# A change to a kernel

A Trainium2 kernel in raw Bass. Each change is traced through the code before it is run; then its result is given, and at the end why.

## The inputs

From the reference program:

~~~python
kernel_name = 'mk_perceiver_d2_seqx_r8_3d9806'
~~~

The reference program's inputs, by name, type and shape:

~~~text
x: float32 [32, 32, 128]
ctx_1024: float32 [32, 257, 128]
L0_attn_Wk: float32 [128, 128]
L0_attn_Wv: float32 [128, 128]
L0_attn_Wr: float32 [128, 128]
L0_attn_Wo: float32 [128, 128]
L0_attn_time_decay: float32 [128]
L0_attn_time_first: float32 [128]
L0_attn_time_mix_key: float32 [128]
L0_attn_time_mix_value: float32 [128]
L0_attn_time_mix_receptance: float32 [128]
L0_ffn_shared_up: float32 [512, 128]
L0_ffn_shared_gate: float32 [512, 128]
L0_ffn_shared_down: float32 [128, 512]
L0_ffn_routed_up: float32 [7, 512, 128]
L0_ffn_routed_gate: float32 [7, 512, 128]
L0_ffn_routed_down: float32 [7, 128, 512]
L0_ffn_router_w: float32 [7, 128]
L1_xattn_w1: float32 [128, 512]
L1_xattn_b1: float32 [512]
L1_xattn_w2: float32 [512, 128]
L1_xattn_b2: float32 [128]
L1_xattn_g1: float32 [128]
L1_xattn_beta1: float32 [128]
L1_xattn_g2: float32 [128]
L1_xattn_beta2: float32 [128]
L1_xattn_g3: float32 [128]
L1_xattn_beta3: float32 [128]
L1_attn_Wq: float32 [128, 128]
L1_attn_bq: float32 [128]
L1_attn_Wk: float32 [128, 128]
L1_attn_bk: float32 [128]
L1_attn_Wv: float32 [128, 128]
L1_attn_bv: float32 [128]
L1_attn_Wo: float32 [128, 128]
L1_attn_bo: float32 [128]
L1_attn_Whel: float32 [16, 64, 8]
L1_attn_bhel: float32 [16, 64]
L1_ffn_gate: float32 [128, 16]
L1_ffn_W1: float32 [16, 128, 256]
L1_ffn_b1: float32 [16, 256]
L1_ffn_W2: float32 [16, 256, 128]
L1_ffn_b2: float32 [16, 128]
~~~

## The kernel

This version passes the check below. Parts that the changes do not touch are left out, as marked.

~~~python
import math
from contextlib import ExitStack
import concourse.bass as bass
from concourse import mybir
F32 = mybir.dt.float32
F32R = mybir.dt.float32r
BF16 = mybir.dt.bfloat16
I32 = mybir.dt.int32
ALU = mybir.AluOpType
ACT = mybir.ActivationFunctionType
AX = mybir.AxisListType
P = 128
NSEQ, T, D = 32, 32, 128
NT = NSEQ * T // P
HT = NT // 2
HN = HT * P
SPT = P // T
SPH = SPT * HT
S = 257
# ... lines 20 to 28 left out
VECS = [("tmk", 1), ("tmv", 1), ("tmr", 1), ("td", 1), ("tf", 1), ("db1", FFD // P), ("bqE", 2), ("bkE", 2), ("bqD", 4), ("bkD", 4),
        ("b1m", NE1 * FF1 // P)]
MATS = [("Wk", D), ("Wv", D), ("Wr", D), ("Wo", D), ("router", NE0 - 1), ("dw1", FFD), ("dw2", FFD),
        ("WqE", D), ("WkE", D), ("WvT", D), ("WoT", D), ("Whel", NH // 2 * 2 * P), ("WqD", 4 * P), ("WkD", 4 * P),
        ("gate", NE1)]
ROWS = [("g1", D), ("be1", D), ("g2", D), ("be2", D), ("g3", D), ("be3", D), ("b2", D), ("bv", D), ("bo", D)]
# ... lines 35 to 46 left out
def build(nc, d):
    with ExitStack() as ctx:
# ... lines 49 to 54 left out
        bank = [turn[k][:, :] for k in range(2)] + [pair[k][:, j, :] for k in range(3) for j in range(2)]
# ... lines 56 to 64 left out
        X = sb("X", [P, NT, D])
        Y = sb("Y", [P, NT, D])
        Y2b = sb("Y2b", [P, NT * D + 8])
        Y2 = Y2b[:, 0:NT * D].rearrange("p (t h) -> p t h", t=NT)
# ... lines 69 to 76 left out
        with nc.sbuf_tensor("arena", [P, NSEQ * (S + 2 * D)], F32) as arena:
            pass
        arena_r = sb("arena_r", [P, NSEQ * (S + 2 * D)], F32R)
        zT = arena[:, 0:NSEQ * S].rearrange("p (b s) -> p b s", s=S)
        z = arena[:, NSEQ * S:NSEQ * (S + 2 * D)].rearrange("p (b c h) -> p b c h", c=2, h=D)
        zlast = sb("zlast", [SPT, NT, D])
        work = sb("work", [P, 18 * HN + 8])
# ... lines 84 to 89 left out
        wraw = sb("wraw", [P, W0C])
        wh = [sb(f"wh{k}", [P, W0C], F32R) for k in range(2)]
        wl = [sb(f"wl{k}", [P, W0C], F32R) for k in range(2)]
        xch = [sb(f"xch{k}", [P, HN], F32R) for k in range(2)]
        xcl = [sb(f"xcl{k}", [P, HN], F32R) for k in range(2)]
        ph = [sb(f"ph{k}", [P, HN], F32R) for k in range(2)]
        pl = [sb(f"pl{k}", [P, HN], F32R) for k in range(2)]
        def slot(k, n=1):
            return work[:, k * HN:(k + n) * HN]
        def vcol(name, k=0, n=1):
            return vec[:, VEC_AT[name][0] + k:VEC_AT[name][0] + k + n]
        def mcol(name, k=0, n=None):
            a, w = MAT_AT[name]
            return mat[:, a + k:a + k + (w if n is None else n)]
# ... lines 104 to 109 left out
        def yt(h):
            return YT[:, h * HN:(h + 1) * HN]
        def blk(ap, i):
            return ap[:, i * P:(i + 1) * P]
# ... lines 114 to 118 left out
        rmix = lambda h, g: slot(3 * h + g)
        rexp = lambda h, k: slot(6 + 4 * h + k)
        mo, tdt = slot(15), slot(16)
        later = lambda v: v.rearrange("p (b t) -> p b t", t=T)[:, :, 1:T]
        first = lambda v: v.rearrange("p (b t) -> p b t", t=T)[:, :, 0:1]
        run = [work[:, 17 * HN:18 * HN + 1], Y2b[:, 0:HN + 1], Y2b[:, HN + 2:2 * HN + 3]]
        rw = lambda h: rexp(h, 0)
        xc = slot(0)
        act_out, prod = [slot(1), slot(2)], [slot(3), slot(4), slot(9), slot(10)]
        moe_copy = lambda h: slot(5 + h)
        g3f = work[0:3 * NE1, 7 * HN:9 * HN]
        sprob, spT, smask = (lambda h: slot(11 + h)), (lambda h: slot(13 + h)), (lambda h: slot(15 + h))
        hid = lambda h: slot(4 * h, 4)
        HEL = [(u // 4, u % 4) for u in range(8)]
        aslot = lambda k: arena[:, k * HN:(k + 1) * HN]
        rot = lambda n: aslot(n % 8)
        dot_q, dot_k = (lambda u: aslot(8 + u % 2)), (lambda u, k: aslot(10 + 2 * k + u % 2))
        rslot = lambda k: arena_r[:, k * HN:(k + 1) * HN]
        qe_h, qe_l = (lambda h, w: rslot(22 + 4 * h + 2 * w)), (lambda h, w: rslot(23 + 4 * h + 2 * w))
        sq = lambda m: slot(4 + 2 * (m % 2), 2)
        n2 = lambda m: slot(8 + m % 2)
# ... lines 140 to 147 stand in the diff
            r, c = (0, k) if k < 12 else (32, k - 12)
            return blk(bias_at[c // 4], c % 4), ones[:, 8 * r:8 * r + 256]
        def own_banks(rows):
            return pair[2][rows, :, :].rearrange("p j (i k t) -> p j i k t", i=2, k=2)[:, :, :, :, rows]
        def own_scores(u, p, rows):
# ... lines 153 to 164 left out
        feat_ready = sem("feat_ready")
# ... lines 166 to 171 left out
        m_logits, m_shift, m_exp, m_parts, m_gT, m_g3 = (
            sem("m_" + n) for n in ("logits", "shift", "exp", "parts", "gT", "g3"))
# ... lines 174 to 176 left out
        h_e, h_eh, h_ec, h_hel, h_sq, h_n2, h_inv, h_norm, h_d, h_dq, h_dk, h_v, h_vb = (
            sem("h_" + n) for n in ("e", "eh", "ec", "hel", "sq", "n2", "inv", "norm", "d", "dq", "dk", "v", "vb"))
        h_s, h_sxa, h_sxd, h_sub, h_exp, h_sum, h_et, h_ets, h_pv, h_o, h_out, h_x = (
# ... lines 180 to 191 left out
        ph4 = [b[:, 0:HN] for b in ph] + [b[:, W1C:W1C + HN] for b in wh]
        pl4 = [b[:, 0:HN] for b in pl] + [b[:, W1C:W1C + HN] for b in wl]
# ... lines 194 to 201 left out
        def _(sp):
            xv = d["x"].rearrange("(t p) h -> p t h", p=P)
            sp.dma_start(X[:, :, :], xv).then_inc(x_loaded, 16)
# ... lines 205 to 213 left out
            for k, (w, cols, n) in enumerate(((d["w0"], W0C, NE0), (d["w1"], W1C, NE1 // 2))):
                m = moe[k]
                if k == 1:
                    sp.wait_ge(moe[0]["wsplit"], NE0 * WCH0)
                    sp.dma_start(wraw[0:34, :], d["hbias"]).then_inc(bias_loaded, 16)
                    sp.wait_ge(h_pv, len(HEL))
                sp.dma_start(wraw[:, 0:cols], w[0]).then_inc(m["wload"], 16)
                with sp.Fori(1, n) as e:
                    sp.wait_ge(m["wsplit"], (WCH0, WCH1)[k] * e)
                    sp.dma_start(wraw[:, 0:cols], w[bass.ds(e, 1), :, :].rearrange("e p n -> p (e n)"))\
                        .then_inc(m["wload"], 16)
            ov = d["out"].rearrange("(t p) h -> p t h", p=P)
            for h in range(2):
                sp.wait_ge(moe[1]["x"], h + 1)
                sp.dma_start(ov[:, h * HT:(h + 1) * HT, :], X[:, h * HT:(h + 1) * HT, :]).then_inc(stored, 16)
            sp.wait_ge(stored, 32)
        @block.tensor
        def _(pe):
            turns = [0]
            def turn4(src):
                n = turns[0]
                turns[0] += 1
                pe.wait_ge(tok_ready, n + 1)
                if n >= 2:
                    pe.wait_ge(feat_ready, n - 1)
                for i in range(HT):
                    last = pe.transpose(blk(bank[n % 2], i), src(i), ident)
                last.then_inc(tr_done, 1)
                return n + 1
# ... lines 243 to 308 left out
            def moe0():
                m = moe[0]
                def spread(expert, un, g):
# ... lines 312 to 314 left out
                    pe.matmul(bank[h], selb[:, bass.ds(expert, 1)].to_broadcast([P, P]),
                              g3b[:, h * HN:(h + 1) * HN], start=True, stop=True).then_inc(m["gbc"], 1)
# ... lines 317 to 340 left out
                for h in range(2):
                    pe.matmul(acc[h], zerob[:, :], g3b[:, h * HN:(h + 1) * HN], start=True, stop=False)
# ... lines 343 to 355 left out
            def moe1():
# ... lines 357 to 359 left out
                for h in range(2):
                    pe.matmul(acc[h], mb2[:, :], g3f[:, h * HN:(h + 1) * HN], start=True, stop=False)
                pe.sem_inc(m["down"], FREE1["down"])
                def up(i, q):
                    k, h, f = STEPS1[q % len(STEPS1)]
                    base, expert = len(STEPS1) * i, 4 * i + q // (2 * NF1)
                    cols = slice(h * HN, (h + 1) * HN)
# ... lines 367 to 374 left out
                    a = slice((k % 2) * 2 * FF1 + f * P, (k % 2) * 2 * FF1 + (f + 1) * P)
                    mm3(bank[2 + q % 4], wh[k // 2][:, a], wl[k // 2][:, a], yTh[:, cols], yTl[:, cols], True, True)\
                        .then_inc(m["mm"], 1)
                def down(i, q):
                    k, h, f = STEPS1[q]
                    pe.wait_ge(m["prod"], len(STEPS1) * i + q + 1 + FREE1["prod"])
                    c = slice((k % 2) * 2 * FF1 + FF1 + f * P, (k % 2) * 2 * FF1 + FF1 + (f + 1) * P)
# ... lines 382 to 394 left out
            for h in range(2):
                n = turn4(lambda i: Y[:, h * HT + i, :])
            pe.wait_ge(feat_ready, n)
# ... lines 398 to 400 left out
            for h in range(2):
                turn4(lambda i: Y[:, h * HT + i, :])
            pe.wait_ge(c_x, 2 * HT)
            for h in range(2):
                for g, name in enumerate(("Wk", "Wv", "Wr")):
                    pe.wait_ge(r_mix, 3 * h + g + 1)
                    pe.matmul(bank[2 + 3 * h + g], mcol(name), rmix(h, g), start=True, stop=True).then_inc(r_kvr, 1)
            for h in range(2):
                pe.wait_ge(r_rw, h + 1)
                for i in range(HT):
                    last = pe.matmul(blk(bank[2 + h], i), blk(rw(h), i), mcol("Wo"), start=True, stop=True)
                last.then_inc(r_out, 1)
            for h in range(2):
                n = turn4(lambda i: Y[:, h * HT + i, :])
            pe.wait_ge(feat_ready, n)
            route("router", NE0 - 1, 3 * NE0, 0)
            moe0()
            for h in range(2):
                n = turn4(lambda i: Y[:, h * HT + i, :])
                pe.wait_ge(feat_ready, n)
                for i in range(HT):
                    y = blk(yt(h), i)
                    last = pe.matmul(blk(bank[2 + h], i), y, y, start=True, stop=True)
                last.then_inc(a_scores, 1)
            for h in range(2):
                n = turn4(lambda i: blk(sprob(h), i))
                pe.wait_ge(feat_ready, n)
                for i in range(HT):
                    last = pe.matmul(blk(bank[6 + h], i), blk(spT(h), i), Y[:, h * HT + i, :], start=True, stop=True)
                last.then_inc(a_out, 1)
            for h in range(2):
                n = turn4(lambda i: Y2[:, h * HT + i, :])
            pe.wait_ge(feat_ready, n)
            pe.wait_ge(a_y2, 2)
            cross(1)
            for h in range(2):
                n = turn4(lambda i: Y2[:, h * HT + i, :])
                pe.wait_ge(feat_ready, n)
                if h == 0:
                    pe.wait_ge(c_x, 4 * HT)
                for f in range(FFD // P):
# ... lines 442 to 444 left out
                    pe.matmul(bank[2 + u % 2], blk(mcol("dw1"), f), yt(h), start=True, stop=True).then_inc(f_h, 1)
                pe.wait_ge(f_relu, (h + 1) * (FFD // P))
                for i in range(HT):
                    for f in range(FFD // P):
# ... lines 449 to 465 stand in the diff
                if u >= 1:
                    pe.wait_ge((h_dq, h_dk)[w], u)
# ... lines 468 to 475 stand in the diff
                    if u >= 3:
# ... lines 477 to 484 stand in the diff
                n, pr = 4 * u + 2 * w + j, 2 * g + j
                if n == 3:
                    pe.wait_ge(f_sum, 2)
                if n >= 4:
                    pe.wait_ge(h_norm, n - 3)
                cols = slice((pr // 4) * 256, (pr // 4 + 1) * 256)
                for c in range(2):
                    bias, one = hel_bias(2 * pr + c)
                    o = bank[2 + n % 4][:, c * 256:(c + 1) * 256]
                    pe.matmul(o, bias, one, start=True, stop=False)
                    last = mm3(o, whel(wh, 2 * pr + c), whel(wl, 2 * pr + c), qe_h(h, w)[:, cols], qe_l(h, w)[:, cols],
                               False, True)
                last.then_inc(h_hel, 1)
            def score(u, p):
                if p == 0:
# ... lines 500 to 505 stand in the diff
                for i in range(2):
                    cols = slice((2 * p + i) * P, (2 * p + i + 1) * P)
                    for k in range(2):
                        for n, (a, b) in enumerate(((rot(4 * u + k), rot(4 * u + 2 + k)), (dot_q(u), dot_k(u, k)))):
                            for j in range(2):
                                rows = slice(64 * j, 64 * j + 64)
# ... lines 512 to 514 left out
            def turn_weights(u):
                pe.wait_ge(h_exp, u + 1)
                pe.wait_ge(h_dq, min(u + 3, 8))
                if u >= 1:
                    pe.wait_ge(h_ets, u)
                if u == 5:
                    pe.wait_ge(feat_ready, 17)
                for i in range(HT):
                    last = pe.transpose(blk(bank[0], i), blk(ex(u), i), ident)
                last.then_inc(h_et, 1)
            def weigh_values(u):
                h, g = HEL[u]
                pe.wait_ge(h_ets, u + 1)
                pe.wait_ge(h_vb, HT * (h + 1))
# ... lines 529 to 534 stand in the diff
                    last = pe.matmul(blk(bank[1], i), blk(ets(u), i), blk(vb(h * HT + i), g), start=True, stop=True)
                last.then_inc(h_pv, 1)
            def values(t, b):
                by_slot = mcol("WvT").rearrange("p (g s x) -> p s g x", g=4, s=4)
                for s in range(4):
                    for j in range(SPT):
                        c = (t * SPT + j) * T
                        last = pe.matmul(b[32 * s:32 * s + 32, 32 * j:32 * j + 32], YT[:, c:c + T], by_slot[:, s],
                                         start=True, stop=True)
                last.then_inc(h_v, 1)
            def turn_results(h):
                pe.wait_ge(h_ets, 4 * h + 4 + (h == 0))
                turn4(lambda i: Y[:, h * HT + i, :])
            def project_out(h):
                pe.wait_ge(h_o, 4 * h + 4 + (h == 0))
                pe.wait_ge(feat_ready, 17 + 2 * h)
# ... lines 551 to 563 stand in the diff
                if u % 4 == 0 and u < len(HEL):
                    pe.wait_ge(y_lo, 3 + u // 4)
                    pe.wait_ge(h_ec, 2 + u // 2)
                if u < len(HEL):
# ... lines 568 to 591 stand in the diff
                    pe.wait_ge(h_o, 7)
                    turn4(lambda i: Y[:, i, :])
                    pe.wait_ge(feat_ready, 18)
                if u >= 2:
                    weigh_values(u - 2)
# ... lines 597 to 603 left out
            n = turn4(lambda i: Y[:, HT + i, :])
            pe.wait_ge(feat_ready, n)
# ... lines 606 to 608 left out
        def _(act):
            count = {"turn": 0, "step": 0, "norm": 0}
            def step(ins):
                count["step"] += 1
                ins.then_inc(act_step, 1)
                act.wait_ge(act_step, count["step"])
            def copy_turned(dst):
                n = count["turn"]
                count["turn"] += 1
                act.wait_ge(tr_done, n + 1)
                act.activation(dst, bank[n % 2], ACT.Copy).then_inc(feat_ready, 1)
            def inverse_std(*halves):
                hs = slice(halves[0] * HT, (halves[-1] + 1) * HT)
                count["norm"] += 1
                act.wait_ge(n_var, count["norm"])
                step(act.activation(ry[:, hs], mv[:, hs, 1], ACT.Ln, bias=eps[:, :]))
                act.activation(ry[:, hs], ry[:, hs], ACT.Exp, scale=-0.5).then_inc(n_inv, 1)
            def round_turned(h):
                act.wait_ge(feat_ready, count["turn"])
                c = slice(h * HN, (h + 1) * HN)
                act.activation(yTh[:, c], YT[:, c], ACT.Copy).then_inc(y_hi, 1)
# ... lines 630 to 633 left out
            inverse_std(0, 1)
            act.preload_act_table(ACT.Gelu_apprx_tanh)
            for h in range(2):
                copy_turned(yt(h))
# ... lines 638 to 641 left out
            inverse_std(0, 1)
            act.wait_ge(const_ready, 1)
            act.activation(tdn[:, :], vcol("td"), ACT.Exp).then_inc(r_decay, 1)
            for h in range(2):
                copy_turned(yt(h))
                act.wait_ge(feat_ready, 2 + h + 1)
                for g, name in enumerate(("tmk", "tmv", "tmr")):
                    act.activation(rmix(h, g), yt(h), ACT.Copy, scale=vcol(name)).then_inc(r_ymix, 1)
# ... lines 650 to 661 left out
            inverse_std(0, 1)
            for h in range(2):
                copy_turned(yt(h))
            for h in range(2):
                round_turned(h)
            act.wait_ge(m_shift, 1)
            act.activation(gq[:, :, 0:NE0 - 1], gq[:, :, 0:NE0 - 1], ACT.Exp).then_inc(m_exp, 1)
            def weights_hi(m, load, k, c, free):
# ... lines 670 to 672 left out
                cols = slice(c * WC, (c + 1) * WC)
                act.activation(wh[k][:, cols], wraw[:, cols], ACT.Copy).then_inc(m["whi"], 1)
# ... lines 675 to 703 left out
            inverse_std(0, 1)
            for h in range(2):
                copy_turned(yt(h))
            for h in range(2):
                act.wait_ge(a_masked, h + 1)
                for i in range(HT):
                    t = h * HT + i
                    last = act.activation(blk(sprob(h), i), blk(smask(h), i), ACT.Exp, bias=nmx[:, t:t + 1],
                                          scale=scale, accum_out=ssum[:, t:t + 1])
                last.then_inc(a_prob, 1)
            for h in range(2):
                copy_turned(spT(h))
            inverse_std(0, 1)
            for h in range(2):
                copy_turned(yt(h))
            for t in range(NT):
                act.wait_ge(c_max, t + 1)
                act.activation(cprobs(t), bank[2 + t % 2][:, 0:S], ACT.Exp, bias=nmx[:, t:t + 1], scale=scale,
                               accum_out=ssum[:, t:t + 1]).then_inc(c_probs, 1)
            inverse_std(0, 1)
            for h in range(2):
                copy_turned(yt(h))
                for f in range(FFD // P):
                    u = h * (FFD // P) + f
                    act.wait_ge(f_h, u + 1)
                    act.activation(hid(h)[:, f * HN:(f + 1) * HN], bank[2 + u % 2], ACT.Relu,
                                   bias=vcol("db1", f)).then_inc(f_relu, 1)
                    if h == 1 and f == 0:
                        inverse_std(0)
            def squares(m):
                if m >= 2:
                    act.wait_ge(h_n2, m - 1)
                for j in range(2):
                    n = 2 * m + j
                    act.wait_ge(h_hel, n + 1)
                    act.activation(sq(m)[:, j * HN:(j + 1) * HN], bank[2 + n % 4], ACT.Square).then_inc(h_sq, 1)
            def inverse(m):
                act.wait_ge(h_n2, m + 1)
                step(act.activation(n2(m), n2(m), ACT.Ln, scale=float(2 ** 20), bias=lntiny[:, :]))
                act.activation(n2(m), n2(m), ACT.Exp, scale=-0.5, bias=(cq, ck)[m % 2][:, :]).then_inc(h_inv, 1)
            def extract(u, p):
                act.wait_ge(h_s, 2 * u + p + 1)
                if u >= 2:
                    act.wait_ge(h_exp, u - 1)
                for j in (2, 3):
# ... lines 749 to 766 stand in the diff
                    act.wait_ge(h_d, 2 * u + 1)
                    if u >= 2:
                        act.wait_ge(h_s, 2 * u - 2)
                    act.activation(dot_q(u), bank[0], ACT.Identity, bias=vcol("bqD", u % 4)).then_inc(h_dq, 1)
                if u >= 2:
                    act.wait_ge(h_sub, u - 1)
                    if u >= 4:
                        act.wait_ge(h_et, u - 3)
                        act.wait_ge(h_sum, u - 3)
# ... lines 776 to 781 stand in the diff
                    act.wait_ge(h_et, u - 1)
                    if u >= 4:
                        act.wait_ge(h_pv, u - 3)
                    act.activation(ets(u - 2), bank[0], ACT.Copy).then_inc(h_ets, 1)
# ... lines 786 to 794 stand in the diff
                    extract(u - 1, 1)
                if u == 9:
                    inverse_std(0)
                    copy_turned(yt(0))
                    round_turned(0)
            copy_turned(oT(1))
            inverse_std(1)
            copy_turned(yt(1))
            round_turned(1)
# ... lines 804 to 807 left out
            def relu(i, q):
# ... lines 809 to 815 left out
                act.activation(act_out[q % 2], bank[2 + q % 4], ACT.Relu, bias=vec[:, bass.ds(at, 1)])\
# ... lines 817 to 832 left out
        def _(pool):
# ... lines 834 to 846 left out
            def y_rest(h, n):
                pool.wait_ge(y_hi, n)
                c = slice(h * HN, (h + 1) * HN)
                pool.tensor_tensor(yTl[:, c], YT[:, c], yTh[:, c].bitcast(F32), ALU.subtract).then_inc(y_lo, 1)
            def weights_lo(m, nch, load, k):
                for c in range(nch):
                    cols = slice(c * WC, (c + 1) * WC)
                    pool.wait_ge(m["whi"], nch * load + c + 1)
                    pool.tensor_tensor(wl[k][:, cols], wraw[:, cols], wh[k][:, cols].bitcast(F32), ALU.subtract)\
# ... lines 856 to 873 left out
            parts = [(wh[0][:, :], wl[0][:, :], mcol("Whel", 0, W0C)),
                     (wh[1][:, 0:HN], wl[1][:, 0:HN], mcol("Whel", W0C, HN)),
                     (xch[0][:, :], xcl[0][:, :], mcol("WqD")), (xch[1][:, :], xcl[1][:, :], mcol("WkD"))]
# ... lines 877 to 879 left out
            for hi, lo, w in parts:
                last = pool.tensor_tensor(lo, w, hi.bitcast(F32), ALU.subtract)
            last.then_inc(h_w, 1)
            def add_squares(m):
                pool.wait_ge(h_sq, 2 * m + 2)
                if m >= 2:
                    pool.wait_ge(h_norm, 2 * m - 2)
                s4 = sq(m).rearrange("p (j c m) -> p j c m", j=2, c=2)
                pool.tensor_tensor(n2(m).rearrange("p (j m) -> p j m", j=2), s4[:, :, 0], s4[:, :, 1], ALU.add)\
                    .then_inc(h_n2, 1)
# ... lines 890 to 896 stand in the diff
                pool.wait_ge(m["wload"], 16 * load + 16)
                if free is not None:
                    pool.wait_ge(m["down"], free)
                for c in range(WCH1):
                    cols = slice(c * WC, (c + 1) * WC)
                    own_wait(pool)
                    pool.tensor_copy(wh[k][:, cols], wraw[:, cols]).then_inc(m["whi"], 1)
                for c in range(WCH1):
                    cols = slice(c * WC, (c + 1) * WC)
                    pool.wait_ge(m["whi"], WCH1 * load + c + 1)
                    pool.tensor_tensor(wl[k][:, cols], wraw[:, cols], wh[k][:, cols].bitcast(F32), ALU.subtract)\
# ... lines 908 to 916 left out
        @block.vector
        def _(dve):
            count = {"step": 0, "norm": 0}
            def step(ins):
# ... lines 921 to 929 stand in the diff
                for t in ts:
# ... lines 931 to 936 stand in the diff
                dve.wait_ge(n_inv, count["norm"])
                step(dve.tensor_tensor(w, r, r, ALU.mult))
                step(dve.scalar_tensor_tensor(w, w, -0.5, v, ALU.mult, ALU.mult))
                step(dve.scalar_tensor_tensor(r, w, 1.5, r, ALU.add, ALU.mult))
                for h in halves:
                    for t in range(h * HT, (h + 1) * HT):
                        last = dve.tensor_scalar(dst[:, t, :], src[:, t, :], mv[:, t, 0:1], ry[:, t:t + 1],
                                                 ALU.subtract, ALU.mult)
                    if after is None:
                        last.then_inc(tok_ready, 1)
                    else:
                        step(last)
                        after(h)
            def along(name):
                return rcol(name).rearrange("p (a h) -> p a h", a=1).to_broadcast([P, HT, D])
            def affine(h, buf, g, b):
                v = buf[:, h * HT:(h + 1) * HT, :]
                step(dve.tensor_tensor(v, v, along(g), ALU.mult))
                return dve.tensor_tensor(v, v, along(b), ALU.add)
            def cross(call):
                def top(t):
                    dve.wait_ge(c_scores, NT * call + t + 1)
                    step(dve.tensor_reduce(nmx[:, t:t + 1], bank[2 + t % 2][:, 0:S], AX.X, ALU.max))
                    dve.tensor_scalar(nmx[:, t:t + 1], nmx[:, t:t + 1], -float(D) ** -0.5, None, ALU.mult)\
                        .then_inc(c_max, 1)
                def result(t):
                    dve.wait_ge(c_out, NT * call + t + 1)
                    o = bank[6 + t % 2]
                    if call == 0:
                        dve.tensor_tensor(X[:, t, :], o[:, 0:D], X[:, t, :], ALU.add).then_inc(c_x, 1)
                    else:
                        dve.scalar_tensor_tensor(Y2[:, t, :], o[:, 0:D], ssum[:, t:t + 1], Y2[:, t, :],
                                                 ALU.mult, ALU.add).then_inc(c_x, 1)
# ... lines 970 to 991 left out
            def softmax_router(ne, r0, call):
                dve.wait_ge(m_logits, call + 1)
                lg = bank[2][:, 0:NT * NE1].rearrange("p (t e) -> p t e", e=NE1)[:, :, 0:ne]
                step(dve.tensor_reduce(gs1[:, :], lg, AX.X, ALU.max))
                dve.tensor_tensor(gq[:, :, 0:ne], lg, over_experts(gs1, ne), ALU.subtract).then_inc(m_shift, 1)
                dve.wait_ge(m_exp, call + 1)
                step(dve.tensor_reduce(gs1[:, :], gq[:, :, 0:ne], AX.X, ALU.add))
                step(dve.reciprocal(gs1[:, :], gs1[:, :]))
                step(dve.tensor_tensor(gp[:, :, r0:r0 + ne], gq[:, :, 0:ne], over_experts(gs1, ne), ALU.mult))
            def keep_top(k, ne, r0, rev):
# ... lines 1002 to 1004 left out
                for j in range(k):
                    step(dve.tensor_reduce(gs1[:, :], qv, AX.X, ALU.max))
                    step(dve.tensor_tensor(rv, qv, over_experts(gs1, ne), ALU.is_equal))
                    step(dve.tensor_tensor(rv, rv, order, ALU.mult))
                    step(dve.tensor_reduce(gs1[:, :], rv, AX.X, ALU.max))
                    step(dve.tensor_tensor(rv, rv, over_experts(gs1, ne), ALU.is_equal))
                    step(dve.scalar_tensor_tensor(qv, rv, -2.0, qv, ALU.mult, ALU.add))
                step(dve.scalar_tensor_tensor(pv, qv, 0.0, pv, ALU.is_lt, ALU.mult))
                step(dve.tensor_reduce(gs1[:, :], pv, AX.X, ALU.add))
            def routing_parts(w, call):
# ... lines 1015 to 1017 left out
                step(dve.tensor_tensor(r, g, p3[0], ALU.subtract))
                step(dve.tensor_copy(p3[1], r))
                step(dve.tensor_tensor(r, r, p3[1], ALU.subtract))
                dve.tensor_copy(p3[2], r).then_inc(m_parts, 1)
                for h in range(2):
                    dve.wait_ge(m_gT, 2 * call + h + 1)
                    src = bank[3 + h].bitcast(BF16)[0:3 * w, 0:HN]
                    c = slice(h * HN, (h + 1) * HN)
                    if call == 1:
                        dve.tensor_copy(g3f[:, c], src)
                    dve.tensor_copy(g3b[0:3 * w, c], src).then_inc(m_g3, 1)
            def moe_end(m):
                for h in range(2):
                    dve.wait_ge(m["back"], h + 1)
                    dve.tensor_tensor(half(X, h), bank[2 + h], half(X, h), ALU.add).then_inc(m["x"], 1)
            dve.wait_ge(x_loaded, 16)
            layernorm((0, 1), X, Y)
            dve.wait_ge(con_loaded, 16)
            cross(0)
            layernorm((0, 1), X, Y)
            dve.wait_ge(const_ready, 1)
            for g, name in enumerate(("tmk", "tmv", "tmr")):
                dve.tensor_scalar(omt[:, g:g + 1], vcol(name), -1.0, 1.0, ALU.mult, ALU.add)
# ... lines 1041 to 1045 left out
            step(dve.tensor_scalar(tdt.rearrange("p (b t) -> p b t", t=T), newseq, tdn[:, :], None, ALU.add))
            for h in range(2):
                dve.wait_ge(feat_ready, 2 + h + 1)
                yv = yt(h).rearrange("p (b t) -> p b t", t=T)
                for g, name in enumerate(("tmk", "tmv", "tmr")):
                    mix = rmix(h, g).rearrange("p (b t) -> p b t", t=T)
                    dve.wait_ge(r_ymix, 3 * h + g + 1)
                    dve.scalar_tensor_tensor(mix[:, :, 1:T], yv[:, :, 0:T - 1], omt[:, g:g + 1], mix[:, :, 1:T],
                                             ALU.mult, ALU.add).then_inc(r_mix, 1)
            mx, num, den = (r[:, 1:HN + 1] for r in run)
            mxp, nump, denp = (r[:, 0:HN] for r in run)
            for h in range(2):
                K, behind, past = bank[2 + 3 * h], rexp(h, 0), rexp(h, 2)
                dve.wait_ge(r_kvr, 3 * h + 1)
                step(dve.tensor_tensor_scan(mx, tdt, K, NEG, ALU.add, ALU.max))
                dve.scalar_tensor_tensor(past, mxp, vcol("tf"), K, ALU.subtract, ALU.subtract)
                step(dve.scalar_tensor_tensor(behind, mxp, tdn[:, :], K, ALU.add, ALU.subtract))
# ... lines 1063 to 1065 left out
            for h in range(2):
# ... lines 1067 to 1071 left out
                dve.tensor_tensor_scan(num, E1S, kv, 0.0, ALU.mult, ALU.add)
                dve.tensor_tensor_scan(den, E1S, E2S, 0.0, ALU.mult, ALU.add)
                dve.wait_ge(r_exp, 3 * h + 3)
                step(dve.tensor_tensor(top, E, V, ALU.mult))
                dve.tensor_tensor(later(top), later(nump), later(top), ALU.add)
                step(dve.tensor_tensor(later(E), later(denp), later(E), ALU.add))
                dve.wait_ge(r_er, h + 1)
                step(dve.scalar_tensor_tensor(mo, rmix(h, 2), 1.0, E, ALU.add, ALU.mult))
                step(dve.reciprocal(mo, mo))
                dve.tensor_tensor(rw(h), top, mo, ALU.mult).then_inc(r_rw, 1)
            for h in range(2):
                dve.wait_ge(r_out, h + 1)
                step(dve.tensor_tensor(half(X, h), bank[2 + h], half(X, h), ALU.add))
            layernorm((0, 1), X, Y)
            softmax_router(NE0 - 1, 1, 0)
            keep_top(TOP0, NE0 - 1, 1, "rev0")
            step(dve.tensor_scalar(gs1[:, :], gs1[:, :], 1e-9, None, ALU.add))
# ... lines 1089 to 1096 left out
            def scale_input(un, g):
                dve.wait_ge(m["gbc"], g + 1)
                dve.tensor_tensor(xc, bank[un % 2], yt(un % 2), ALU.mult).then_inc(m["xcm"], 1)
            def input_lo(un, g):
                dve.wait_ge(m["xch"], g + 1)
                dve.tensor_tensor(xcl[un % 2][:, :], xc, xch[un % 2][:, :].bitcast(F32), ALU.subtract)\
# ... lines 1103 to 1120 left out
            def body0(i, last):
                for q in range(len(STEPS0)):
# ... lines 1123 to 1125 left out
                    dve.tensor_tensor(pl[q % 2][:, :], prod[q % 4], ph[q % 2][:, :].bitcast(F32), ALU.subtract)\
# ... lines 1127 to 1134 left out
            layernorm((0, 1), X, Y)
            for h in range(2):
                hs = slice(h * HT, (h + 1) * HT)
# ... lines 1138 to 1140 left out
                step(dve.tensor_tensor(s3, bank[2 + h].rearrange("p (t k) -> p t k", t=HT), causal, ALU.add))
                step(dve.tensor_reduce(nmx[:, hs], s3, AX.X, ALU.max))
                dve.tensor_scalar(nmx[:, hs], nmx[:, hs], -float(D) ** -0.5, None, ALU.mult).then_inc(a_masked, 1)
            for h in range(2):
                hs = slice(h * HT, (h + 1) * HT)
                dve.wait_ge(a_prob, h + 1)
                dve.sem_inc(tok_ready, 1)
                step(dve.reciprocal(ssum[:, hs], ssum[:, hs]))
            for h in range(2):
                dve.wait_ge(a_out, h + 1)
                for i in range(HT):
                    t = h * HT + i
                    last = dve.scalar_tensor_tensor(Y2[:, t, :], blk(bank[6 + h], i), ssum[:, t:t + 1], Y[:, t, :],
                                                    ALU.mult, ALU.add)
                last.then_inc(a_y2, 1)
            dve.wait_ge(a_y2, 2)
            layernorm((0, 1), Y2, Y2, lambda h: affine(h, Y2, "g1", "be1").then_inc(tok_ready, 1))
            dve.wait_ge(tok_ready, 12)
            cross(1)
            layernorm((0, 1), Y2, Y2, lambda h: affine(h, Y2, "g2", "be2").then_inc(tok_ready, 1))
            def stage_bias():
                dve.wait_ge(bias_loaded, 16)
                dve.wait_ge(bias_zero, 2)
                for c, b in enumerate(bias_at):
                    raw = wraw[0:34, c * HN:(c + 1) * HN]
                    step(dve.tensor_copy(b[0:34, :], raw))
# ... lines 1167 to 1173 stand in the diff
                step(dve.tensor_tensor(v, v, along("b2"), ALU.add))
                if h == 0:
                    stage_bias()
# ... lines 1177 to 1196 stand in the diff
                    dve.wait_ge(h_s, 2 * u - 2)
                bias = vcol("bkD", u % 4)
                dve.tensor_scalar(dot_k(u, 0), bank[1], bias, ccol("maskA"), ALU.add, ALU.mult)
                dve.tensor_scalar(dot_k(u, 1), bank[1], bias, ccol("maskB"), ALU.add, ALU.mult).then_inc(h_dk, 1)
            def extract(u, p):
# ... lines 1202 to 1204 left out
                for j in (0, 1):
                    rows = slice(T * j, T * j + T)
                    last = dve.tensor_copy(own_scores(u, p, rows), own_banks(rows))
                last.then_inc(h_sxd, 1)
            def normalise(m):
# ... lines 1210 to 1212 left out
                for j in range(2):
                    n = 2 * m + j
                    inv = n2(m)[:, j * 256:(j + 1) * 256].rearrange("p (b s) -> p b s", s=T // 2)
                    for c in range(2):
                        out = rot(n).rearrange("p (b c s) -> p c b s", c=2, s=T // 2)[:, c]
                        src = bank[2 + n % 4][:, c * 256:(c + 1) * 256].rearrange("p (b s) -> p b s", s=T // 2)
# ... lines 1219 to 1225 stand in the diff
                    last = dve.tensor_tensor(vb(t).rearrange("p (g b s x) -> p b g s x", g=4, b=4, s=4)[:, j], v, keep,
                                             ALU.mult)
                last.then_inc(h_vb, 1)
            def softmax_shift(u):
# ... lines 1230 to 1232 left out
                step(dve.tensor_reduce(hm, s3, AX.X, ALU.max))
                top = hm.rearrange("p (g a) -> p g a", a=1).to_broadcast([P, NH, T])
                dve.tensor_tensor(s3, s3, top, ALU.subtract).then_inc(h_sub, 1)
            def softmax_sum(u):
                dve.wait_ge(h_exp, u + 1)
                r = hsum(u)
                step(dve.tensor_reduce(r, ex(u).rearrange("p (g t) -> p g t", t=T), AX.X, ALU.add))
                dve.reciprocal(r, r).then_inc(h_sum, 1)
            def result(u):
# ... lines 1242 to 1244 left out
                for j in range(SPT):
                    rows = slice(T * j, T * j + T)
                    inv = hsum(u)[rows, :].rearrange("p (i s a) -> p i s a", i=4, a=1).to_broadcast([T, HT, 4, HD])
                    src = bank[1][rows, :].rearrange("p (i b s x) -> p b i s x", i=4, b=4, s=4)[:, j]
                    out = Y[rows, h * HT:(h + 1) * HT, g * 32:(g + 1) * 32].rearrange("p i (s x) -> p i s x", s=4)
                    last = dve.tensor_tensor(out, src, inv, ALU.mult)
                last.then_inc(h_o, 1)
                if g == 3:
                    dve.wait_ge(h_o, u + 1)
                    v = Y[:, h * HT:(h + 1) * HT, :]
                    dve.tensor_tensor(v, v, along("bv"), ALU.add).then_inc(tok_ready, 1)
                    xv = X[:, h * HT:(h + 1) * HT, :]
                    step(dve.tensor_tensor(xv, xv, along("bo"), ALU.add))
            def add_out(h):
                dve.wait_ge(h_out, h + 1)
# ... lines 1260 to 1270 stand in the diff
                    normalise(2 * u)
                if 1 <= u <= len(HEL):
# ... lines 1273 to 1282 stand in the diff
                    extract(u - 1, 1)
                if u == 6:
                    add_out(0)
                if 1 <= u <= len(HEL):
                    softmax_shift(u - 1)
                if u == 8:
                    layernorm((0,), X, Y)
            add_out(1)
            dve.wait_ge(h_x, 2)
            layernorm((1,), X, Y)
# ... lines 1293 to 1309 left out
            def body1(i, last):
                for q in range(len(STEPS1)):
# ... lines 1312 to 1314 left out
                    dve.tensor_tensor(pl4[q % 4], prod[q % 4], ph4[q % 4].bitcast(F32), ALU.subtract)\
# ... lines 1316 to 1319 left out
def kernel(**inputs):
# ... lines 1321 to 1355 left out
    vecs = {"tmk": a["L0_attn_time_mix_key"][:, None], "tmv": a["L0_attn_time_mix_value"][:, None],
            "tmr": a["L0_attn_time_mix_receptance"][:, None], "td": a["L0_attn_time_decay"][:, None],
            "tf": a["L0_attn_time_first"][:, None], "db1": columns(a["L1_xattn_b1"], FFD // P),
            "bqE": parity_bias(a["L1_attn_bq"]), "bkE": parity_bias(a["L1_attn_bk"]),
            "bqD": strips(a["L1_attn_bq"][:, None]).reshape(4, P).T, "bkD": strips(a["L1_attn_bk"][:, None]).reshape(4, P).T,
            "b1m": columns(a["L1_ffn_b1"].reshape(-1), NE1 * FF1 // P)}
    mats = {"Wk": a["L0_attn_Wk"], "Wv": a["L0_attn_Wv"], "Wr": a["L0_attn_Wr"], "Wo": a["L0_attn_Wo"],
            "router": a["L0_ffn_router_w"].T, "dw1": a["L1_xattn_w1"], "dw2": chunks(a["L1_xattn_w2"]),
            "WqE": a["L1_attn_Wq"].T, "WkE": a["L1_attn_Wk"].T, "WvT": a["L1_attn_Wv"][slot_feats].T,
            "WoT": a["L1_attn_Wo"].T[slot_feats], "Whel": whel, "WqD": strips(a["L1_attn_Wq"]),
            "WkD": strips(a["L1_attn_Wk"]), "gate": a["L1_ffn_gate"]}
    rows = {"g1": a["L1_xattn_g1"], "be1": a["L1_xattn_beta1"], "g2": a["L1_xattn_g2"], "be2": a["L1_xattn_beta2"],
            "g3": a["L1_xattn_g3"], "be3": a["L1_xattn_beta3"], "b2": a["L1_xattn_b2"],
# ... lines 1369 to 1413 left out
~~~

## The check

Each version is built for the chip and then run in the instruction-level simulator with its race detector on. The run must end, and the outputs must be finite and agree with the reference within bounds. A version can fail by a data race, a semaphore race, a deadlock, NaN or inf, wrong values, a read of memory that it has not written, or a refusal by the build. The simulator fills memory that was never written with NaN and refuses most reads of bytes that still belong to an earlier tile. The race detector takes semaphore waits and drains, with what follows from them, as order. Queue order serves between TensorE's matmuls and transposes, except in the row-tile case below; on another engine it does not order a compute instruction's write after an earlier compute instruction's read, whatever the distance. It also counts as data races, when nothing orders them, two engines on one PSUM bank and 32-partition quadrant, reads included; two matmuls from different row tiles of one tiling mode into one bank and quadrant; and two Pool instructions in which different Q7 cores both read or both write the same 16 partitions, the cores being counted from each operand's start partition. A wait on an engine's compute instruction covers its earlier compute instructions. Most reads of SBUF or PSUM bytes last written under another tensor's name are refused, padding included.

## Change 1, to the kernel above

~~~diff
--- before.py
+++ after.py
@@ -140,8 +140,8 @@
         sx, ex, ets = (lambda u: slot(10 + u % 2)), (lambda u: slot(12 + u % 2)), (lambda u: slot(14 + u % 2))
         oT = lambda h: slot(16)
         hsum, hm = (lambda u: hstat[:, 16 * (u % 2):16 * (u % 2) + 16]), hstat[:, 32:48]
-        vb_at = [Y2b[:, 0:HN], Y2b[:, HN:2 * HN], arena[:, 30 * HN:31 * HN], arena[:, 31 * HN:32 * HN],
-                 wraw[:, 0:HN], wraw[:, HN:2 * HN], wraw[:, 2 * HN:3 * HN], slot(17)]
+        vb_at = [Y2b[:, 0:HN], wraw[:, 0:HN], arena[:, 30 * HN:31 * HN], arena[:, 31 * HN:32 * HN],
+                 Y2b[:, HN:2 * HN], wraw[:, HN:2 * HN], wraw[:, 2 * HN:3 * HN], slot(17)]
         vb = lambda t: vb_at[t]
         bias_at, ones = [ph[0], ph[1], pl[0]], pl[1]
         def hel_bias(k):
@@ -449,17 +449,13 @@
                         last = pe.matmul(blk(bank[4 + h], i), blk(hid(h), f * HT + i), blk(mcol("dw2"), f),
                                          start=f == 0, stop=f == FFD // P - 1)
                 last.then_inc(f_out, 1)
-            def project(h):
+            def project(h, w, b):
                 parity = yt(h).rearrange("p (m c) -> p c m", c=2)
-                if h == 1:
-                    pe.wait_ge(h_ec, 2)
-                    pe.wait_ge(h_vb, HT)
-                for w, name in enumerate(("WqE", "WkE")):
-                    for g in range(2):
-                        for c in range(2):
-                            last = pe.matmul(bank[6 + w][64 * c:64 * c + 64, g * 256:(g + 1) * 256],
-                                             mcol(name, g * 64, 64), parity[:, c, :], start=True, stop=True)
-                    last.then_inc(h_e, 1)
+                for g in range(2):
+                    for c in range(2):
+                        last = pe.matmul(b[64 * c:64 * c + 64, g * 256:(g + 1) * 256],
+                                         mcol(("WqE", "WkE")[w], g * 64, 64), parity[:, c, :], start=True, stop=True)
+                last.then_inc(h_e, 1)
             def dots(u, w):
                 h, g = HEL[u]
                 cols = slice(h * HN, (h + 1) * HN)
@@ -468,8 +464,10 @@
                 if w == 0:
                     if u >= 3:
                         pe.wait_ge(h_ets, u - 2)
-                    if u >= 2:
-                        pe.wait_ge(h_vb, min(HT + u - 1, NT))
+                    if u in (3, 4):
+                        pe.wait_ge(h_ec, u)
+                    if u >= 5:
+                        pe.wait_ge(h_vb, min(HT + 2 * (u - 4), NT))
                     if u == 7:
                         pe.wait_ge(feat_ready, 17)
                 else:
@@ -477,8 +475,6 @@
                         pe.wait_ge(h_o, u - 2)
                     if u == 7:
                         pe.wait_ge(h_x, 1)
-                    if u == 1:
-                        pe.wait_ge(feat_ready, 16)
                 mm3(bank[w], blk(xch[w], g), blk(xcl[w], g), yTh[:, cols], yTl[:, cols], True, True).then_inc(h_d, 1)
             def rotate(u, w, j):
                 h, g = HEL[u]
@@ -500,6 +496,8 @@
                     pe.wait_ge(h_norm, 4 * u + 4)
                     pe.wait_ge(h_dq, u + 1)
                     pe.wait_ge(h_dk, u + 1)
+                if 2 * u + p == 0:
+                    pe.wait_ge(h_vb, HT)
                 if 2 * u + p >= 1:
                     pe.wait_ge(h_sxa, 2 * u + p)
                     pe.wait_ge(h_sxd, 2 * u + p)
@@ -529,6 +527,8 @@
                 pe.wait_ge(h_dk, min(u + 3, 8))
                 if u >= 1:
                     pe.wait_ge(h_o, u)
+                if u == 0:
+                    pe.wait_ge(feat_ready, 16)
                 if u == 5:
                     pe.wait_ge(h_x, 1)
                 for i in range(HT):
@@ -551,13 +551,10 @@
                 for i in range(HT):
                     last = pe.matmul(blk(bank[1], i), blk(oT(h), i), mcol("WoT"), start=True, stop=True)
                 last.then_inc(h_out, 1)
-            def prepare(h):
-                if h == 1:
-                    pe.wait_ge(h_dk, 1)
-                n = turn4(lambda i: Y[:, h * HT + i, :])
-                pe.wait_ge(feat_ready, n)
-                project(h)
-            prepare(0)
+            n = turn4(lambda i: Y[:, i, :])
+            pe.wait_ge(feat_ready, n)
+            for w in range(2):
+                project(0, w, bank[6 + w])
             pe.wait_ge(h_w, 1)
             pe.wait_ge(h_bias, 1)
             for u in range(len(HEL) + 2):
@@ -568,24 +565,28 @@
                     for w in range(2):
                         dots(u, w)
                     for w in range(2):
+                        if u == 2 and w == 1:
+                            pe.wait_ge(h_dk, 3)
+                            turn4(lambda i: Y[:, HT + i, :])
                         for j in range(2):
                             rotate(u, w, j)
                 if u == 0:
                     for t in range(HT):
-                        if t >= 2:
-                            pe.wait_ge(h_vb, t - 1)
-                        values(t, bank[6 + t % 2])
-                    prepare(1)
-                    pe.wait_ge(h_ec, 4)
+                        values(t, blk(bank[6], t))
                 if u >= 2:
                     turn_weights(u - 2)
                 if 1 <= u <= len(HEL):
                     score(u - 1, 0)
-                if 1 <= u <= HT:
+                if 2 <= u <= 5:
                     pe.wait_ge(h_dq, u + 1)
-                    if u >= 2:
-                        pe.wait_ge(h_ets, u - 1)
-                    values(HT + u - 1, bank[0])
+                    pe.wait_ge(h_ets, u - 1)
+                    if u == 2:
+                        pe.wait_ge(feat_ready, 16)
+                    if u <= 3:
+                        project(1, u - 2, bank[0])
+                    else:
+                        for t in (2 * (u - 4), 2 * (u - 4) + 1):
+                            values(HT + t, blk(bank[0], t))
                 if u == 6:
                     turn_results(0)
                 if u == 9:
@@ -749,18 +750,17 @@
                     rows = slice(T * j, T * j + T)
                     last = act.activation(own_scores(u, p, rows), own_banks(rows), ACT.Copy)
                 last.then_inc(h_sxa, 1)
-            def prepare(h):
-                copy_turned(yt(h))
-                for w, name in enumerate(("bqE", "bkE")):
-                    act.wait_ge(h_e, 2 * h + w + 1)
-                    for g in range(2):
-                        c = slice(g * 256, (g + 1) * 256)
-                        last = act.activation(qe_h(h, w)[:, c], bank[6 + w][:, c], ACT.Identity, bias=vcol(name, g))
-                    last.then_inc(h_eh, 1)
-                round_turned(h)
+            def project(h, w, b):
+                act.wait_ge(h_e, 2 * h + w + 1)
+                for g in range(2):
+                    c = slice(g * 256, (g + 1) * 256)
+                    last = act.activation(qe_h(h, w)[:, c], b[:, c], ACT.Identity, bias=vcol(("bqE", "bkE")[w], g))
+                last.then_inc(h_eh, 1)
             inverse_std(0)
-            prepare(0)
-            inverse_std(1)
+            copy_turned(yt(0))
+            for w in range(2):
+                project(0, w, bank[6 + w])
+            round_turned(0)
             inverse_std(1)
             for u in range(len(HEL) + 2):
                 if u < len(HEL):
@@ -776,6 +776,8 @@
                     act.activation(ex(u - 2), sx(u - 2), ACT.Exp, scale=0.5 * float(HD) ** -0.5).then_inc(h_exp, 1)
                 if u < len(HEL):
                     squares(2 * u)
+                    if u == 2:
+                        copy_turned(yt(1))
                     squares(2 * u + 1)
                     inverse(2 * u)
                 if u >= 2:
@@ -786,9 +788,13 @@
                 if u < len(HEL):
                     inverse(2 * u + 1)
                 if u == 0:
-                    prepare(1)
+                    inverse_std(1)
+                if u == 2:
+                    round_turned(1)
                 if 1 <= u <= len(HEL):
                     extract(u - 1, 0)
+                if u in (2, 3):
+                    project(1, u - 2, bank[0])
                 if u == 6:
                     copy_turned(oT(0))
                 if 1 <= u <= len(HEL):
@@ -890,7 +896,7 @@
             y_rest(0, 3)
             for m in range(2 * len(HEL)):
                 add_squares(m)
-                if m == 1:
+                if m == 6:
                     y_rest(1, 4)
             def split_pair(load, k, free):
                 m = moe[1]
@@ -921,9 +927,8 @@
                 count["step"] += 1
                 ins.then_inc(dve_step, 1)
                 dve.wait_ge(dve_step, count["step"])
-            def layernorm(halves, src, dst, after=None):
+            def statistics(halves, src):
                 ts = range(halves[0] * HT, (halves[-1] + 1) * HT)
-                hs = slice(ts[0], ts[-1] + 1)
                 for t in ts:
                     last = dve.bn_stats(st[:, t, :], src[:, t, :])
                 step(last)
@@ -931,6 +936,11 @@
                     last = dve.bn_aggr(mv[:, t, :], st[:, t, :])
                 count["norm"] += 1
                 last.then_inc(n_var, 1)
+            def layernorm(halves, src, dst, after=None):
+                statistics(halves, src)
+                normal(halves, src, dst, after)
+            def normal(halves, src, dst, after=None):
+                hs = slice(halves[0] * HT, (halves[-1] + 1) * HT)
                 dve.wait_ge(n_var, count["norm"])
                 v, r, w = ve[:, hs], ry[:, hs], rt[:, hs]
                 step(dve.tensor_scalar(v, mv[:, hs, 1], EPS, None, ALU.add))
@@ -1167,7 +1177,7 @@
                     last = dve.scalar_tensor_tensor(b[0:34, :], b[0:34, :].bitcast(F32), ccol("biaslo")[0:34, :], raw,
                                                     ALU.mult, ALU.add)
                 last.then_inc(h_bias, 1)
-            def finish_decoder(h):
+            def decoder_sum(h):
                 dve.wait_ge(tok_ready, 13 + h)
                 dve.wait_ge(tr_done, 13 + h)
                 v = Y2[:, h * HT:(h + 1) * HT, :]
@@ -1177,20 +1187,24 @@
                 dve.wait_ge(f_out, h + 1)
                 dve.tensor_tensor(half(Y2, h), bank[4 + h], half(Y2, h), ALU.add).then_inc(f_sum, 1)
                 dve.wait_ge(f_sum, h + 1)
-                layernorm((h,), Y2, Y2, lambda h: step(affine(h, Y2, "g3", "be3")))
+                statistics((h,), Y2)
+            def decoder_end(h):
+                normal((h,), Y2, Y2, lambda h: step(affine(h, Y2, "g3", "be3")))
                 step(dve.tensor_tensor(half(X, h), half(Y2, h), half(X, h), ALU.add))
-                layernorm((h,), X, Y)
-            def split_qk(h):
-                for w, name in enumerate(("bqE", "bkE")):
-                    dve.wait_ge(h_eh, 2 * h + w + 1)
-                    for g in range(2):
-                        c = slice(g * 256, (g + 1) * 256)
-                        last = dve.scalar_tensor_tensor(qe_l(h, w)[:, c], bank[6 + w][:, c], vcol(name, g),
-                                                        qe_h(h, w)[:, c].bitcast(F32), ALU.add, ALU.subtract)
-                    last.then_inc(h_ec, 1)
-            finish_decoder(0)
-            split_qk(0)
-            finish_decoder(1)
+                statistics((h,), X)
+            def split_qk(h, w, b):
+                dve.wait_ge(h_eh, 2 * h + w + 1)
+                for g in range(2):
+                    c = slice(g * 256, (g + 1) * 256)
+                    last = dve.scalar_tensor_tensor(qe_l(h, w)[:, c], b[:, c], vcol(("bqE", "bkE")[w], g),
+                                                    qe_h(h, w)[:, c].bitcast(F32), ALU.add, ALU.subtract)
+                last.then_inc(h_ec, 1)
+            decoder_sum(0)
+            decoder_end(0)
+            normal((0,), X, Y)
+            decoder_sum(1)
+            for w in range(2):
+                split_qk(0, w, bank[6 + w])
             def mask_dot(u):
                 dve.wait_ge(h_d, 2 * u + 2)
                 if u >= 2:
@@ -1219,7 +1233,7 @@
                         last = dve.scalar_tensor_tensor(out, inv, (QF, 1.0)[m % 2] * 1e12, src, ALU.min, ALU.mult)
                     last.then_inc(h_norm, 1)
             def value_blocks(t, b):
-                dve.wait_ge(h_v, t + 1)
+                dve.wait_ge(h_v, HT if t < HT else t // 2 * 2 + 2)
                 keep = ccol("slot4").rearrange("p (a s x) -> p a s x", a=1, s=4).to_broadcast([P, 4, 4, HD])
                 for j in range(SPT):
                     v = b[:, 32 * j:32 * j + 32].rearrange("p (g a x) -> p g a x", g=4, a=1).to_broadcast([P, 4, 4, HD])
@@ -1260,11 +1274,12 @@
                 dve.tensor_tensor(half(X, h), bank[1], half(X, h), ALU.add).then_inc(h_x, 1)
             dve.wait_ge(h_bias, 1)
             for u in range(len(HEL) + 2):
-                if u == 0:
-                    for t in range(HT):
-                        value_blocks(t, bank[6 + t % 2])
                 if u < len(HEL):
                     mask_dot(u)
+                if u == 0:
+                    decoder_end(1)
+                    for t in range(HT):
+                        value_blocks(t, blk(bank[6], t))
                 if u >= 2:
                     softmax_sum(u - 2)
                 if u < len(HEL):
@@ -1273,10 +1288,13 @@
                     extract(u - 1, 0)
                 if u < len(HEL):
                     normalise(2 * u + 1)
-                if u == 0:
-                    split_qk(1)
-                if 1 <= u <= HT:
-                    value_blocks(HT + u - 1, bank[0])
+                if u == 1:
+                    normal((1,), X, Y)
+                if u in (2, 3):
+                    split_qk(1, u - 2, bank[0])
+                if u in (4, 5):
+                    for t in (2 * (u - 4), 2 * (u - 4) + 1):
+                        value_blocks(HT + t, blk(bank[0], t))
                 if u >= 2:
                     result(u - 2)
                 if 1 <= u <= len(HEL):
~~~

### Trace

1. Hunks in order.
 - `vb_at`: blocks 1 and 4 swap places (`wraw[:, 0:HN]` and `Y2b[:, HN:2 * HN]`).
 - PE `project(h, w, b)`: one matrix per call, bank passed in; its h == 1 waits on `h_ec` and `h_vb` go.
 - `dots`: bank[0] waits become `h_ec` (u 3, 4) and `h_vb` (u >= 5); the `feat_ready` 16 wait leaves u == 1.
 - `score`: first call waits `h_vb` HT. `weigh_values(0)` waits `feat_ready` 16.
 - PE loop: second-half turn moves to u == 2; `values` 0..3 go to blocks of bank[6]; second-half projections go to bank[0] at u 2, 3, values at u 4, 5.
 - ACT: `prepare` is split in the same way; Pool: `y_rest(1, 4)` moves to m == 6.
 - DVE: `layernorm` splits into `statistics` and `normal`; decoder, `split_qk` and `value_blocks` move.

2. Buffers of `vb_at`. HN = 512, so Y2 half 0 is Y2b columns 0:512 and half 1 is 512:1024. At u = 0 DVE writes vb 0..3: Y2b half 0, wraw 0:512, arena slots 30 and 31. Is wraw still read by `stage_bias`? Its last instruction increments `h_bias`, and DVE passes `dve.wait_ge(h_bias, 1)` before the loop. The next wraw DMA waits `h_pv` 8. vb(4) overwrites Y2 half 1 only at u = 4, after the stepped reads of `decoder_end(1)` at u = 0. Closed; each block is written whole, under its buffer's own name, before `weigh_values` reads it behind `h_vb` 4 or 8.

3. Norm pairing. Call the statistics a (Y2 half 0), b (X half 0), c (Y2 half 1), d (X half 1). DVE order is a in `decoder_sum(0)`, normal a and b in `decoder_end(0)`, normal b, c in `decoder_sum(1)`, normal c and d in `decoder_end(1)` at u = 0, normal d at u = 1. No statistics come between one set and its `normal`, so `count["norm"]` is right each time. ACT runs `inverse_std(0)` for a (decoder loop), `inverse_std(0)` for b, `inverse_std(1)` for c before the loop, and `inverse_std(1)` for d at the end of u = 0. Counts and halves match. Is mv or ry overwritten early? bn_aggr d follows `step(last)` of normal c, which waited on `n_inv`; ACT rewrites ry for d only after `n_var` d. Ordered.

4. Start-up order. PE turn 14 needs `tok_ready` 15, which comes from normal b; `decoder_sum(1)` needs `f_out` 2, which PE gave before turn 14. `split_qk(0)` then needs `h_eh` 1 and 2 from ACT. PE at u = 0 waits `y_lo` 3 and `h_ec` 2. ACT passes round_turned(0), and Pool gives `y_lo` 3. Nothing here waits backwards.

5. Bank[6] at u = 0. `project(0, 0, bank[6])` is read by ACT, then by DVE behind `h_eh`; PE's `h_ec` 2 precedes `values(t, blk(bank[6], t))`. Four blocks of 128 columns fill exactly 512. Every matmul is start and stop, with K = 128 and M = 32, so a cleared written bit does no harm: the Trainium skill's PSUM page says that the clearing matmul clears bits, not data. `value_blocks` now waits `h_v` 4, so DVE does not read the bank while PE writes. Could `score(0, 0)` hit the bank during that read? `if 2 * u + p == 0: pe.wait_ge(h_vb, HT)` closes it.

6. Cycle at u = 0? DVE: mask_dot(0) needs `h_d` 2; `decoder_end(1)` needs ACT's c, which precedes ACT's loop; value_blocks needs `h_v` 4. PE reaches values after rotates n = 0..3, which need `f_sum` 2, already given in `decoder_sum(1)`. ACT's d follows inverse(1), which needs `h_n2` 2 from Pool; Pool waits on no `h_norm` for m < 2. `n_var` d does not depend on ACT's d. All proceed.

7. Turn 15. At u = 2, w = 1, PE waits `h_dk` 3, so DVE has finished bank[1] of dots(2, 1); `tok_ready` 16 comes from normal d at DVE u = 1. That normal follows normalise(3) and needs `n_inv` d from ACT u = 0. ACT copies between squares(4) and squares(5): squares(4) needs `h_hel` 10, given by rotate(2, 0, 0..1) before the turn; squares(5) needs 12, given after it. Same order on both queues. The next writer of bank[1] is `weigh_values(0)`, which waits `feat_ready` 16; dots(3, 1) waits `h_o` 1.
 The copy overwrites YT half 1, whose last earlier reader, the dw1 matmul, ACT covered through `f_h`.

8. Bank[0] through the loop. u = 1: no extra user remains; dots(2, 0) waits `h_dq` 2. u = 2: dots, then turn_weights(0) after `h_dq` 3, then project(1, 0) after `h_ets` 1 and `feat_ready` 16. ACT's project waits `h_e` 3, DVE's split waits `h_eh` 3, and dots(3, 0) waits `h_ec` 3. u = 3 gives `h_e`, `h_eh` and `h_ec` 4; dots(4, 0) waits 4. u = 4: values 4 and 5 after `h_ets` 3; DVE waits 4 // 2 * 2 + 2 = 6; dots(5, 0) waits `h_vb` 6. u = 5: values 6 and 7, DVE waits `h_v` 8; dots(6, 0) waits min(8, 8) = 8. Turn 16 at u = 6 follows `h_ets` 5. No ACT, DVE and PE overlap remains on this bank.

9. Cycle at u = 2 or 3? PE issues score(1, 0) before project(1, 0). ACT's extract(1, 0) needs `h_s` 3, then its project. DVE's extract(1, 0) and normalise(5) come before split_qk. score(1, 0) needs `h_norm` 8, given at DVE u = 1. No reverse wait found.

10. Second-half operands. PE at u = 4 waits `y_lo` 4 and `h_ec` 4. Pool's y_rest(1, 4) comes after add_squares(6), which needs `h_sq` 14 (ACT u = 3) and `h_norm` 10 (DVE u = 2). `y_hi` 4 is ACT's round_turned(1) at u = 2. All precede PE's u = 4 without needing it. qe half 1 sits in slots 26..29, clear of vb slots 30 and 31 and dot slots up to 13.

11. Same-engine DVE hazards: normal d writes Y half 1 and reads X half 1; result(4) and the later X additions come after many stepped waits, and a wait covers earlier instructions. Operands stay legal: ScalarE and VectorE read PSUM, Pool touches only SBUF.

12. Weighing: the riskiest new accesses are the shared bank[0] in u = 2..5 and turn 15 in bank[1]; the first is closed by the `h_ec` and `h_vb` waits in `dots`, the second by `h_dk` 3 and `feat_ready` 16. Some middle lines of `dots`, `extract` and `result` are left out, but they are unaltered. The forecast is that the version passes.

Verdict before the run: it passes the check (chance of passing: 88 in 100).

### Result

The version passed the check. It also gave the right result on a Trainium2 chip.

## Why change 1 passed

A near version failed with a data race:

~~~text
PsumBankConflict: PSUM bank conflict (core 0): DVE READ(pair2) and the earlier PE WRITE(pair2) both use PSUM bank 6, partitions 0-31, and nothing orders them: the earlier instruction is PE instruction #1104 and engine DVE is only synchronized with PE instructions through #1068.
Prior Instruction I-1256 :  PE Matmult out=[dt.float32@pair2_set+480:[[1024, 32], [1, 32]]] in=[dt.float32@mat_set+1799:[[5143, 128], [32, 4], [1, 8]], dt.float32@YT_set+480:[[1024, 128], [1, 32]]] start_tensor_calc=True stop_tensor_calc=True tile_size=(128, 32) tile_position=(0, 0) 
[cut]
~~~

From that version to this one:

~~~diff
--- before.py
+++ after.py
@@ -1234,5 +1234,5 @@
                     last.then_inc(h_norm, 1)
             def value_blocks(t, b):
-                dve.wait_ge(h_v, t + 1)
+                dve.wait_ge(h_v, HT if t < HT else t // 2 * 2 + 2)
                 keep = ccol("slot4").rearrange("p (a s x) -> p a s x", a=1, s=4).to_broadcast([P, 4, 4, HD])
                 for j in range(SPT):
~~~

The place most easily broken is bank 6 at `u == 0`. The change puts four value results side by side in it, `values(t, blk(bank[6], t))`, where two banks took turns before. A read of block 0 is then safe only when PE has finished all four blocks, since columns do not separate accesses: the Trainium skill's PSUM page says that two engines on one bank and 32-partition quadrant collide even on disjoint columns, and the checker counts them so.

`dve.wait_ge(h_v, HT if t < HT else t // 2 * 2 + 2)` gives 4 for t 0 to 3, then 6, 6, 8, 8 for the pairs in `bank[0]`.

The near version waited `t + 1`. Its message names a PE write at pair2 column 480, with YT column 480: that is t = 3, j = 3, s = 0. It is the 52nd of 64 matmuls and the last of `values(0)` is the 16th; the difference, 36, equals 1104 - 1068. So the wait covered only `values(0)`, and the read is likely `value_blocks(0, ...)`. Afterwards `if 2 * u + p == 0: pe.wait_ge(h_vb, HT)` holds `score` off that bank until the reads end.

The trace in hindsight. The forecast was right. Step 5 decided it: "`value_blocks` now waits `h_v` 4" is the line on which the near version failed, and the `h_vb` wait in `score` closes the other side. Step 8 has the right 6 and 8 for the second half.

Step 12 is false in "Some middle lines of `dots`, `extract` and `result` are left out": `dots` is printed whole between the kernel and the diff; only DVE's `extract` and `result` have gaps, and step 9 judges the waits of DVE's `extract` without its hidden lines. The pass settles the ordering doubts of steps 6, 7 and 9 in the simulator; the chip run gave the right result.

To carry over. When results that had taken turns in two PSUM banks are packed as blocks of one bank, and the writer does not wait for the reader between the blocks, check that the reader's first wait counts the last write to the whole bank, since disjoint columns do not keep two engines apart in one quadrant.
